# A change to a kernel

A Trainium2 kernel in raw Bass. Each change is traced through the code before it is run; then its result is given, and at the end why.

## The inputs

From the reference program:

~~~python
kernel_name = 'mk_macaron_d2_jaxref_r8_bc55f7'
~~~

The reference program's inputs, by name, type and shape:

~~~text
L0_attn_x: float32 [8, 512, 128]
L0_attn_Wq: float32 [1024, 128]
L0_attn_Wk: float32 [1024, 128]
L0_attn_Wv: float32 [1024, 128]
L0_attn_Wo: float32 [128, 1024]
L0_attn_bo: float32 [128]
L0_ffn_w_gate: float32 [352, 128]
L0_ffn_w_up: float32 [352, 128]
L0_ffn_w_down: float32 [128, 352]
L1_attn_w_qkv: float32 [6, 128, 384]
L1_attn_w_out: float32 [6, 128, 128]
L1_attn_b_out: float32 [6, 128]
L1_attn_gamma: float32 [6, 128]
L1_attn_beta: float32 [6, 128]
L1_ffn_Wg: float32 [8, 128]
L1_ffn_W1: float32 [8, 256, 128]
L1_ffn_W2: float32 [8, 256, 128]
L1_ffn_W3: float32 [8, 128, 256]
~~~

## The kernel

This version passes the check below. Parts that the changes do not touch are left out, as marked.

~~~python
from contextlib import ExitStack
import concourse.bass as bass
from concourse import mybir
F32 = mybir.dt.float32
I32 = mybir.dt.int32
F16 = mybir.dt.float16
ALU = mybir.AluOpType
ACT = mybir.ActivationFunctionType
AX = mybir.AxisListType
ds = bass.ds
P = 128
NB = 8
TPB = 4
SEQ = TPB * P
NT = NB * TPB
HEADS, DH = 16, 64
PAIRS = HEADS // 2
UPP = 2 * TPB
INTER = 352
INTER_PAD = 384
BLK = 16
E = 8
EH = 256
DEPTH = 6
LN_EPS = 1e-5
SM_EPS = 1e-10
W_ATTN = 64.0
W_MOE = 256.0
EXP_MASK = 0x7F800000
RSQRT_SEED = float(0x5F3759DF)
ROUND_TO_HALF = 1.5 * 2.0 ** 22
class Chain:
    def __init__(self, eng, sem, base=0):
        self.eng, self.sem, self.base, self.n = eng, sem, base, 0
# ... lines 35 to 38 left out
LN_LINKS = 15
FP4_LINKS = 8
def ln_stats(nc, ch, src, w, summed=False):
# ... lines 42 to 76 left out
        last = p.tensor_tensor(y, y, s, ALU.mult)
        ch.link(last)
def ln_apply(nc, src, dst, w, first=0):
    for t in range(src.shape[1]):
        c = slice(first + t, first + t + 1)
        last = nc.vector.tensor_scalar(dst[:, t, :], src[:, t, :], w["mean"][:, c], w["rstd"][:, c], ALU.subtract, ALU.mult)
    return last
def layer_norm(nc, ch, src, dst, w):
    ln_stats(nc, ch, src, w)
    ch.link(ln_apply(nc, src, dst, w))
# ... lines 87 to 93 left out
    ch.link(nc.vector.tensor_reduce(amax, blk(src), AX.X, ALU.max, apply_absolute_value=True))
# ... lines 95 to 105 left out
def ln_scratch(sb, tag, n=TPB):
    return {"stats": sb(f"{tag}_stats", [P, n, 6]), **{x: sb(f"{tag}_{x}", [P, n]) for x in ("mean", "gap", "var", "rstd", "tmp")}}
class Scope:
    def __init__(self, nc, ctx, tag):
        self.nc, self.ctx, self.tag = nc, ctx, tag
    def sb(self, name, shape, dt=F32):
        return self.ctx.enter_context(self.nc.sbuf_tensor(f"{self.tag}_{name}", shape, dt))
    def bank(self, name, n=1):
        shape = [P, 512] if n == 1 else [P, n, 512]
        return self.ctx.enter_context(self.nc.psum_tensor(f"{self.tag}_{name}", shape, F32))
    def sem(self, name):
        return self.ctx.enter_context(self.nc.semaphore(f"{self.tag}_{name}"))
def load_stage(nc, mem, dram):
    with ExitStack() as ctx:
# ... lines 120 to 130 left out
        REST = INTER - 2 * P
        with nc.Block() as block:
            @block.sync
            def _(sp):
                sp.wait_ge(zeroed, 2)
                for i, name in enumerate(("w_gate", "w_up")):
                    dst = wgu[:, i * INTER_PAD:(i + 1) * INTER_PAD].rearrange("p (j k) -> p j k", k=P)
                    sp.dma_start(dst[:, 0:2, :], dram[name][0:2 * P, :].rearrange("(j p) k -> p j k", p=P)).then_inc(loaded, 16)
                    sp.dma_start(dst[0:REST, 2, :], dram[name][2 * P:INTER, :]).then_inc(loaded, 16)
                sp.dma_start(wd[:], dram["w_down"]).then_inc(loaded, 16)
                x_tiles = dram["x"].rearrange("b (q p) d -> p (b q) d", p=P)
                for b in range(NB):
                    sp.dma_start(mem["x"][:, b * TPB:(b + 1) * TPB, :], x_tiles[:, b * TPB:(b + 1) * TPB, :])\
                      .then_inc(mem["x_loaded"], 16)
                for i, name in enumerate(("wqT", "wkT", "wvT")):
                    sp.dma_start(mem["w_attn"][:, i, :], dram[name]).then_inc(mem["attn_w_loaded"], 16)
                sp.dma_start(mem["woT"][:], dram["woT"].rearrange("(g k) n -> k g n", k=P)).then_inc(mem["attn_w_loaded"], 16)
                sp.dma_start(mem["bo"][:], dram["bo"].to_broadcast([P, P])).then_inc(mem["attn_w_loaded"], 16)
            @block.scalar
            def _(act):
                act.wait_ge(loaded, 80)
                act.wait_ge(mem["x_loaded"], 16 * NB)
                act.dma_start(mem["w12T"][:, :, 0:EH], dram["w1T"]).then_inc(mem["moe_w_loaded"], 16)
                act.dma_start(mem["w12T"][:, :, EH:2 * EH], dram["w2T"]).then_inc(mem["moe_w_loaded"], 16)
                act.dma_start(mem["w3T"][:], dram["w3T"].rearrange("e (j p) d -> p e j d", p=P)).then_inc(mem["moe_w_loaded"], 16)
                act.dma_start(mem["wgT"][:], dram["wgT"]).then_inc(mem["moe_w_loaded"], 16)
                act.dma_start(mem["wqkv"][:], dram["w_qkv"].rearrange("l d n -> d l n")).then_inc(mem["l1_w_loaded"], 16)
                act.dma_start(mem["wv1T"][:], dram["wv1T"].rearrange("l c d -> c l d")).then_inc(mem["l1_w_loaded"], 16)
                act.dma_start(mem["wout"][:], dram["w_out"].rearrange("l c j -> c l j")).then_inc(mem["l1_w_loaded"], 16)
                act.dma_start(mem["gammaT"][:], dram["gammaT"]).then_inc(mem["l1_w_loaded"], 16)
                act.dma_start(mem["betaT"][:], dram["betaT"]).then_inc(mem["l1_w_loaded"], 16)
                act.dma_start(mem["boutb"][:], dram["b_out"].to_broadcast([P, DEPTH, P])).then_inc(mem["l1_w_loaded"], 16)
                act.wait_ge(turned, 3)
                nc.scalar.copy(mem["wguT"][:, 0:INTER], banks[0][:, 0:INTER])
                nc.scalar.copy(mem["wguT"][:, INTER:2 * INTER], banks[1][:, 0:INTER])
                nc.scalar.copy(mem["wdT"][:], banks[2][:, 0:INTER_PAD])
            @block.gpsimd
            def _(pool):
                ident = mem["ident"]
                nc.gpsimd.memset(ident[:], 0.0).then_inc(dq_done, 1)
                pool.wait_ge(dq_done, 1)
                nc.gpsimd.affine_select(out=ident[:], in_=ident[:], compare_op=ALU.not_equal, fill=1.0, base=0,
                                        pattern=[[-1, P]], channel_multiplier=1)
                nc.gpsimd.memset(dq_d[:, INTER:INTER_PAD], 0.0)
                pool.wait_ge(q_done, 1)
                fp4_rescale(nc, q_gu[:], sc_gu[:], dq_gu[:])
                pool.wait_ge(q_done, 2)
                fp4_rescale(nc, q_d[:], sc_d[:], dq_d[:, 0:INTER]).then_inc(dq_done, 1)
            @block.vector
            def _(dve):
                for i in range(2):
                    last = nc.vector.memset(wgu[96:P, i * INTER_PAD + 2 * P:(i + 1) * INTER_PAD], 0.0).then_inc(zeroed, 1)
                for e in range(E):
                    nc.vector.memset(mem["rank"][:, e:e + 1], float(E - e))
                dve.wait_ge(loaded, 80)
                ch = Chain(dve, chain)
                fp4_grid(nc, ch, wgu[:], q_gu[:], sc_gu[:], w)
                nc.vector.sem_inc(q_done, 1)
                fp4_grid(nc, ch, wd[:], q_d[:], sc_d[:], w)
                nc.vector.sem_inc(q_done, 1)
                dve.wait_ge(mem["x_loaded"], 16 * NB)
            @block.tensor
            def _(pe):
                pe.wait_ge(dq_done, 2)
                for i, src in enumerate((dq_gu[:, 0:INTER_PAD], dq_gu[:, INTER_PAD:], dq_d[:])):
                    for j in range(3):
                        last = nc.tensor.transpose(banks[i][:, j * P:(j + 1) * P], src[:, j * P:(j + 1) * P], mem["ident"][:])
                    last.then_inc(turned, 1)
def ffn_stage(nc, mem, tag):
    UT = 2
    UPG = 4
    GT = UT * UPG
    UNITS = NT // UT
    with ExitStack() as ctx:
# ... lines 205 to 224 left out
        GROUPS = NT // GT
        HALF = GT * P // 2
# ... lines 227 to 263 left out
            def _(pool):
                nc.gpsimd.memset(hq[0][:, :, INTER:INTER_PAD], 0.0).then_inc(padded, 1)
                nc.gpsimd.memset(hq[1][:, :, INTER:INTER_PAD], 0.0).then_inc(padded, 1)
                def x_part(g):
                    pool.wait_ge(xg_done, g + 1)
                    if g:
                        pool.wait_ge(x_turned, 2 * g)
                    fp4_rescale(nc, xg[:], xsc[:], xq[:]).then_inc(xq_done, 1)
                x_part(0)
                for n in range(UNITS):
                    i = n % 2
                    pool.wait_ge(hg_done, n + 1)
                    if n >= 2:
                        pool.wait_ge(h_turned, n - 1)
                    nc.gpsimd.tensor_tensor(
                        hq[i][:, :, 0:INTER].rearrange("p t (b k) -> p t b k", k=BLK),
                        hg[i][:].rearrange("p (t b k) -> p t b k", t=UT, k=BLK),
                        hsc[i][:].rearrange("p (t b) -> p t b", t=UT).unsqueeze(3)
                        .to_broadcast([P, UT, INTER // BLK, BLK]), ALU.mult).then_inc(hq_done, 1)
                    if n % UPG == 0 and n + UPG < UNITS:
                        x_part(n // UPG + 1)
            @block.scalar
            def _(act):
                def silu_gate(n):
                    act.wait_ge(gu_done, n + 1)
                    nc.scalar.activation(silu[:], gate[:, :, 0:INTER], ACT.Silu).then_inc(silu_done, 1)
                def h_out(n):
                    act.wait_ge(h_turned, n + 1)
                    nc.scalar.copy(hqT[n % 2][:], turn_h[:, :, 0:INTER_PAD]).then_inc(hqT_ready, 1)
                def x_out(g, k):
                    for j in range(2):
                        act.wait_ge(x_turned, 2 * g + j + 1)
                        nc.scalar.copy(xqT[k][:, j * HALF:(j + 1) * HALF], turn_x[:]).then_inc(xqT_ready, 1)
                x_out(0, 0)
                silu_gate(0)
                for n in range(UNITS):
                    if n + 1 < UNITS:
                        act.wait_ge(h_done, n + 1)
                        silu_gate(n + 1)
                    if n:
                        h_out(n - 1)
                    g = n // UPG
                    if n % UPG == 1 and g + 1 < GROUPS:
                        x_out(g + 1, (g + 1) % 2)
                h_out(UNITS - 1)
# ... lines 309 to 359 left out
def norm_stage(nc, mem, tag, gating, splits, w_loaded=None, late_splits=(), summed=False):
    with ExitStack() as ctx:
# ... lines 362 to 376 left out
        with nc.Block() as block:
            @block.vector
            def _(dve):
# ... lines 380 to 389 left out
                dve.wait_ge(l_out, NB)
                def pick(src, value, onehot):
                    ch.link(v.tensor_reduce(value[:], src[:], AX.X, ALU.max))
                    ch.link(v.tensor_tensor(onehot[:], src[:], bc(value[:]), ALU.is_equal))
# ... lines 394 to 409 left out
            def _(act):
                def weights_high(splits, first):
                    for src, hi, lo, scale in splits:
                        nc.scalar.mul(src, src, scale).then_inc(w_scaled, 1)
                    for i, (src, hi, lo, scale) in enumerate(splits):
                        act.wait_ge(w_scaled, first + i + 1)
                        nc.scalar.copy(hi, src).then_inc(w_hi, 1)
                if splits:
                    act.wait_ge(*w_loaded)
# ... lines 419 to 435 left out
            def _(pool):
                def weights_low(splits, first):
                    for i, (src, hi, lo, scale) in enumerate(splits):
                        pool.wait_ge(w_hi, first + i + 1)
                        nc.gpsimd.tensor_tensor(lo, src, hi, ALU.subtract)
                weights_low(splits, 0)
                nc.gpsimd.sem_inc(x_lo, 2)
                for b in range(NB):
                    cols = slice(b * SEQ, (b + 1) * SEQ)
                    pool.wait_ge(x_hi, b + 3)
                    nc.gpsimd.tensor_tensor(mem["xT"][:, 1, cols], xTb[b % 2][:], mem["xT"][:, 0, cols], ALU.subtract)\
                      .then_inc(x_lo, 1)
                weights_low(late_splits, len(splits))
            @block.tensor
            def _(pe):
                nc.tensor.sem_inc(t_done, 2)
                nc.tensor.sem_inc(x_hi, 2)
                if gating:
                    pe.wait_ge(mem["moe_w_loaded"], 64)
                for b in range(NB + 1):
                    if b < NB:
                        pe.wait_ge(xn_done, b + 1)
                        pe.wait_ge(x_hi, b + 1)
                        for t in range(TPB):
                            last = nc.tensor.transpose(turned[b % 2][:, t * P:(t + 1) * P], xn[b % 2][:, t, :], mem["ident"][:])
                        last.then_inc(t_done, 1)
                    if gating and b:
                        k = (b - 1) % 2
                        pe.wait_ge(x_hi, b + 2)
                        if b > 2:
                            pe.wait_ge(l_out, b - 2)
                        for t in range(TPB):
                            last = nc.tensor.matmul(logit_bank[k][:, t * E:(t + 1) * E], xTb[k][:, t * P:(t + 1) * P],
                                                    mem["wgT"][:], start=True, stop=True)
                        last.then_inc(l_done, 1)
def attn_stage(nc, mem, tag):
    with ExitStack() as ctx:
        s = Scope(nc, ctx, tag)
        PAIRS_ALL = NB * PAIRS
        RING = 3
        SHRINK = 64.0
        SCALES = (DH ** -0.5 / W_ATTN / 4.0, 1.0 / W_ATTN / 16.0)
        both = [s.sb(f"both{i}", [P, 2, 2, SEQ], F16) for i in range(RING)]
        kh = [s.sb(f"kh{i}", [P, 2, SEQ], F16) for i in range(RING)]
        kl = [s.sb(f"kl{i}", [P, 2, SEQ], F16) for i in range(RING)]
        part = [s.sb(f"part_{n}", [P, 2, SEQ], F16) for n in "qk"]
        vv = [s.sb(f"v{i}", [P, TPB, P]) for i in range(4)]
        pT = [s.sb(f"pT{i}", [P, 2, TPB, SEQ]) for i in range(2)]
        psum = [mem["w_attn"][:, i, :].rearrange("p (h q) -> p h q", h=2) for i in range(2)]
        total, rinv = mem["w_attn"][:, 2, 0:SEQ], mem["w_attn"][:, 2, SEQ:2 * SEQ]
        nmax = [s.sb(f"nmax{i}", [P, P], F16) for i in range(2)]
        ident16 = s.sb("ident16", [P, P], F16)
        mrow = [s.sb(f"mrow{i}", [TPB, P], F16) for i in range(2)]
        oT = [s.sb(f"oT{i}", [P, SEQ]) for i in range(2)]
        ones = s.sb("ones", [P, DH])
        score = [s.bank(f"score{i}") for i in range(2)]
        turned = [s.bank(f"turned{i}") for i in range(2)]
        pv, sums, proj, out = (s.bank(n) for n in ("pv", "sums", "proj", "out"))
# ... lines 494 to 496 left out
             "set_up", "proj_done", "hi_done", "lo_done", "v_out", "s_done", "s_read", "t_done", "exp_done", "chain",
             "added", "sums_done", "total_done", "rinv_done", "pv_done", "o_done", "out_done", "biased", "x_added", "m_done",
             "m_out"))
        s_in = [s.sem(f"s_in{i}") for i in range(RING)]
        t_in = [s.sem(f"t_in{i}") for i in range(RING)]
        m_in = [s.sem(f"m_in{i}") for i in range(2)]
        S_DMAS, T_DMAS = 8, 2
        halves = (slice(0, DH), slice(DH, P))
        live = lambda g: 0 <= g < PAIRS_ALL
        PERIODS = range(-2, PAIRS_ALL + 2)
        M_ALL = 2 * PAIRS_ALL
        with nc.Block() as block:
            @block.sync
            def _(sp):
                def to_rows(g, which, part_i):
                    src = part[which]
                    k = g % RING
                    for head in range(2):
                        rows = src[halves[head], part_i, :]
                        if which == 0 and part_i == 0:
                            sp.dma_start(both[k][0:DH, :, head, :], rows.unsqueeze(1).to_broadcast([DH, 2, SEQ])).then_inc(s_in[k], 16)
                        elif which == 0:
                            sp.dma_start(both[k][DH:P, 0, head, :], rows).then_inc(s_in[k], 16)
                        elif part_i == 0:
                            sp.dma_start(kh[k][0:DH, head, :], rows).then_inc(s_in[k], 16)
                            sp.dma_start(kh[k][DH:P, head, :], rows).then_inc(s_in[k], 16)
                        else:
                            sp.dma_start(kl[k][0:DH, head, :], rows).then_inc(t_in[k], 16)
                def max_row(g, head):
                    sp.wait_ge(m_out, 2 * g + head + 1)
                    sp.dma_start(both[g % RING][DH:DH + 1, 1, head, :].rearrange("o (t q) -> o t q", q=P), mrow[head][:])\
                      .then_inc(m_in[head], 16)
                sp.wait_ge(set_up, RING + 3)
                for g in PERIODS:
                    if live(g):
                        max_row(g, 1)
                    if live(g + 2):
                        if g + 2 >= RING:
                            sp.wait_ge(t_done, 8 * (g + 3 - RING))
                        sp.wait_ge(hi_done, 2 * (g + 2) + 1)
                        to_rows(g + 2, 0, 0)
                        sp.wait_ge(lo_done, 2 * (g + 2) + 1)
                        to_rows(g + 2, 0, 1)
                        sp.wait_ge(hi_done, 2 * (g + 2) + 2)
                        to_rows(g + 2, 1, 0)
                        sp.wait_ge(lo_done, 2 * (g + 2) + 2)
                        to_rows(g + 2, 1, 1)
                    if live(g + 1):
                        max_row(g + 1, 0)
            @block.gpsimd
            def _(pool):
                links = 0
                for g in range(PAIRS_ALL):
                    for head in range(2):
                        if g >= 2:
                            pool.wait_ge(sums_done, g - 1)
                        acc = psum[g % 2][:, head, :]
                        pool.wait_ge(exp_done, 8 * g + 4 * head + 2)
                        nc.gpsimd.tensor_tensor(acc, pT[g % 2][:, head, 0, :], pT[g % 2][:, head, 1, :], ALU.add).then_inc(chain, 1)
                        links += 1
                        pool.wait_ge(chain, links)
                        pool.wait_ge(exp_done, 8 * g + 4 * head + 3)
                        nc.gpsimd.tensor_tensor(acc, acc, pT[g % 2][:, head, 2, :], ALU.add).then_inc(chain, 1)
                        links += 1
                        pool.wait_ge(chain, links)
                        pool.wait_ge(exp_done, 8 * g + 4 * head + 4)
                        nc.gpsimd.tensor_tensor(acc, acc, pT[g % 2][:, head, 3, :], ALU.add).then_inc(added, 1)
                    if g % PAIRS == 3:
                        xt = mem["x"][:, g // PAIRS * TPB:(g // PAIRS + 1) * TPB, :]
                        nc.gpsimd.tensor_tensor(xt, xt, mem["bo"][:].unsqueeze(1).to_broadcast([P, TPB, P]), ALU.add)\
                          .then_inc(biased, 1)
            @block.vector
            def _(dve):
                def neg_max(g, i):
                    head, qt = divmod(i, TPB)
                    dve.wait_ge(s_done, UPP * g + i + 1)
                    nc.vector.tensor_reduce(nmax[head][:, qt:qt + 1], score[i % 2][:], AX.X, ALU.max, negate=True)\
                      .then_inc(s_read, 1)
                def max_row(g, head):
                    dve.wait_ge(m_done, 2 * g + head + 1)
                    if g:
                        dve.wait_ge(m_in[head], 16 * g)
                    nc.vector.tensor_copy(mrow[head][:], sums[0:TPB, 0:P]).then_inc(m_out, 1)
                def low(g, which):
                    dve.wait_ge(hi_done, 2 * g + 1 + which)
                    scale = SCALES[which]
                    pair = part[which]
                    nc.vector.scalar_tensor_tensor(out=pair[:, 1, :], in0=proj[:], scalar=scale, in1=pair[:, 0, :], op0=ALU.mult,
                                                   op1=ALU.subtract).then_inc(lo_done, 1)
                def inv_total(g):
                    dve.wait_ge(total_done, g + 1)
                    nc.vector.reciprocal(rinv, total).then_inc(rinv_done, 1)
                def normalise(g):
                    dve.wait_ge(pv_done, g + 1)
                    dve.wait_ge(rinv_done, g + 1)
                    if g >= 2:
                        dve.wait_ge(out_done, g - 1)
                    nc.vector.tensor_tensor(oT[g % 2][:], pv[:], rinv, ALU.mult).then_inc(o_done, 1)
                def add_x(b):
                    dve.wait_ge(out_done, (b + 1) * PAIRS)
                    dve.wait_ge(biased, b + 1)
                    xt = mem["x"][:, b * TPB:(b + 1) * TPB, :]
                    nc.vector.tensor_tensor(xt, out[:].rearrange("p (t d) -> p t d", d=P), xt, ALU.add).then_inc(x_added, 1)
                nc.vector.memset(nmax[0][:], 0.0)
                nc.vector.memset(nmax[1][:], 0.0)
                nc.vector.tensor_copy(ident16[:], mem["ident"][:]).then_inc(set_up, 1)
                for i in range(RING):
                    nc.vector.memset(both[i][DH:P, 1, :, :], 0.0)
                    nc.vector.memset(kl[i][DH:P, :, :], 0.0).then_inc(set_up, 1)
                nc.vector.memset(ones[:], 1.0).then_inc(set_up, 1)
                dve.wait_ge(set_up, RING + 2)
                for i in range(RING):
                    last = nc.vector.memset(kl[i][DH:DH + 1, :, :], 1.0)
                last.then_inc(set_up, 1)
                for g in PERIODS:
                    if live(g + 1):
                        neg_max(g + 1, 0)
                        neg_max(g + 1, 1)
                    if live(g):
                        max_row(g, 1)
                    if live(g + 1):
                        neg_max(g + 1, 2)
                        neg_max(g + 1, 3)
                    if live(g + 2):
                        low(g + 2, 0)
                        low(g + 2, 1)
                    if live(g - 1):
                        inv_total(g - 1)
                    if live(g + 1):
                        max_row(g + 1, 0)
                        neg_max(g + 1, 4)
                        neg_max(g + 1, 5)
                    if live(g - 1):
                        normalise(g - 1)
                    if live(g + 1):
                        neg_max(g + 1, 6)
                        neg_max(g + 1, 7)
                    if live(g - 2) and (g - 2) % PAIRS == PAIRS - 1:
                        add_x((g - 2) // PAIRS)
            @block.scalar
            def _(act):
                def high(g, which):
                    act.wait_ge(proj_done, 3 * g + 1 + which)
                    if g:
                        act.wait_ge(s_in[(g - 1) % RING], 16 * S_DMAS * ((g - 1) // RING + 1))
                        act.wait_ge(t_in[(g - 1) % RING], 16 * T_DMAS * ((g - 1) // RING + 1))
                    scale = SCALES[which]
                    nc.scalar.mul(part[which][:, 0, :], proj[:], scale).then_inc(hi_done, 1)
                def values_in(g):
                    act.wait_ge(proj_done, 3 * g + 3)
                    if g >= 4:
                        act.wait_ge(pv_done, g - 3)
                    nc.scalar.mul(vv[g % 4][:].rearrange("p t d -> p (t d)"), proj[:], 1.0 / W_ATTN).then_inc(v_out, 1)
                def exp(g, i):
                    head, kt = divmod(i, TPB)
                    act.wait_ge(t_done, 8 * g + i + 1)
                    if i == 0 and g >= 2:
                        act.wait_ge(pv_done, g - 1)
                        act.wait_ge(added, 2 * (g - 1))
                    nc.scalar.activation(pT[g % 2][:, head, kt, :], turned[i % 2][:], ACT.Exp, scale=SHRINK)\
                      .then_inc(exp_done, 1)
                def total_out(g):
                    act.wait_ge(sums_done, g + 1)
                    if g:
                        act.wait_ge(rinv_done, g)
                    nc.scalar.activation(total, sums[:], ACT.Copy, bias=SM_EPS).then_inc(total_done, 1)
                for g in PERIODS:
                    if live(g):
                        exp(g, 0)
                        exp(g, 1)
                        exp(g, 2)
                    if live(g + 2):
                        high(g + 2, 0)
                    if live(g):
                        exp(g, 3)
                    if live(g + 2):
                        high(g + 2, 1)
                    if live(g - 1):
                        total_out(g - 1)
                    if live(g):
                        for i in range(4, 7):
                            exp(g, i)
                    if live(g + 2):
                        values_in(g + 2)
                    if live(g):
                        exp(g, 7)
            @block.tensor
            def _(pe):
                XY = [(0, 0), (0, 1), (1, 0)]
                def scores(g, i):
                    head, qt = divmod(i, TPB)
                    use = UPP * g + i
                    k = g % RING
                    if i == 0:
                        pe.wait_ge(s_in[k], 16 * S_DMAS * (g // RING + 1))
                    if use >= 2:
                        pe.wait_ge(s_read, use - 1)
                    nc.tensor.matmul(score[i % 2][:], both[k][:, 0, head, qt * P:(qt + 1) * P], kh[k][:, head, :], start=True,
                                     stop=True).then_inc(s_done, 1)
                def max_turned(g, head):
                    pe.wait_ge(s_read, UPP * g + (head + 1) * TPB)
                    if 2 * g + head:
                        pe.wait_ge(m_out, 2 * g + head)
                    if g >= 2:
                        pe.wait_ge(total_done, g - 1)
                    nc.tensor.matmul(sums[:, 0:P], nmax[head][:], ident16[:], start=True, stop=True).then_inc(m_done, 1)
                def scores_turned(g, i):
                    head, kt = divmod(i, TPB)
                    k = g % RING
                    tile = slice(kt * P, (kt + 1) * P)
                    if i == 0:
                        pe.wait_ge(t_in[k], 16 * T_DMAS * (g // RING + 1))
                    if kt == 0:
                        pe.wait_ge(m_in[head], 16 * (g + 1))
                    n = 8 * g + i
                    if n >= 2:
                        pe.wait_ge(exp_done, n - 1)
                    nc.tensor.matmul(turned[i % 2][:], kh[k][:, head, tile], both[k][:, 0, head, :], start=True, stop=False)
                    nc.tensor.matmul(turned[i % 2][:], kl[k][:, head, tile], both[k][:, 1, head, :], start=False, stop=True)\
                      .then_inc(t_done, 1)
                def project(g, which):
                    b, pair = divmod(g, PAIRS)
                    cols = slice(pair * P, (pair + 1) * P)
                    w = mem["w_attn16"][:, which]
                    x = lambda part_i, first, n: mem["xT"][:, part_i, b * SEQ + first:b * SEQ + first + n]
                    if which == 0 and g:
                        pe.wait_ge(v_out, g)
                    elif which == 1:
                        pe.wait_ge(lo_done, 2 * g + 1)
                    elif which == 2:
                        pe.wait_ge(lo_done, 2 * g + 2)
                    if which < 2:
                        for i, (w_part, x_part) in enumerate(XY):
                            last = nc.tensor.matmul(proj[:], w[:, w_part, cols], x(x_part, 0, SEQ), start=(i == 0), stop=(i == 2))
                    else:
                        for t in range(TPB):
                            for i, (x_part, w_part) in enumerate(XY):
                                last = nc.tensor.matmul(proj[:, t * P:(t + 1) * P], x(x_part, t * P, P), w[:, w_part, cols],
                                                        start=(i == 0), stop=(i == 2))
                    last.then_inc(proj_done, 1)
                def values(g):
                    pe.wait_ge(added, 2 * (g + 1))
                    if g:
                        pe.wait_ge(total_done, g)
                    pe.wait_ge(m_out, min(2 * g + 4, M_ALL))
                    for head in range(2):
                        last = nc.tensor.matmul(sums[halves[head], :], ones[:], psum[g % 2][:, head, :], start=True, stop=True)
                    last.then_inc(sums_done, 1)
                    pe.wait_ge(v_out, g + 1)
                    if g:
                        pe.wait_ge(o_done, g)
                    for kt in range(TPB):
                        for head in range(2):
                            last = nc.tensor.matmul(pv[halves[head], :], vv[g % 4][:, kt, halves[head]], pT[g % 2][:, head, kt, :],
                                                    start=(kt == 0), stop=(kt == TPB - 1))
                    last.then_inc(pv_done, 1)
                def output(g):
                    pair = g % PAIRS
                    pe.wait_ge(o_done, g + 1)
                    if pair == 0 and g:
                        pe.wait_ge(x_added, g // PAIRS)
                    for t in range(TPB):
                        tile = slice(t * P, (t + 1) * P)
                        last = nc.tensor.matmul(out[:, tile], oT[g % 2][:, tile], mem["woT"][:, pair, :],
                                                start=(pair == 0 and t == 0), stop=(pair == PAIRS - 1), skip_group_check=True)
                    last.then_inc(out_done, 1)
                pe.wait_ge(set_up, RING + 3)
                for g in PERIODS:
                    for i in range(UPP):
                        if live(g + 1):
                            scores(g + 1, i)
                        if live(g):
                            scores_turned(g, i)
                        if i == 1 and live(g):
                            max_turned(g, 1)
                        if i == 2 and live(g + 2):
                            project(g + 2, 0)
                        if i == 3:
                            if live(g + 2):
                                project(g + 2, 1)
                            if live(g - 2):
                                output(g - 2)
                            if live(g - 1):
                                values(g - 1)
                            if live(g + 1):
                                max_turned(g + 1, 0)
                        if i == 6 and live(g + 2):
                            project(g + 2, 2)
def moe_stage(nc, mem, tag, out=None, sums=False):
    with ExitStack() as ctx:
        s = Scope(nc, ctx, tag)
# ... lines 788 to 795 left out
        LOOK = 3
        HALVES = EH // P
        UNITS = E * HALVES
        with nc.Block() as block:
            @block.sync
            def _(sp):
                if out is None:
                    return
                stored = mem["stored"]
                for b in range(NB):
                    sp.wait_ge(added, 2 + E * (b + 1))
                    sp.dma_start(out[:, b * TPB:(b + 1) * TPB, :], mem["x"][:, b * TPB:(b + 1) * TPB, :]).then_inc(stored, 16)
            @block.vector
            def _(dve):
                def gated(n, u):
                    dve.wait_ge(silu_done, n + 1)
                    nc.vector.tensor_tensor(gT[u % 4][:], silu[u % 2][:], h2[u % 2][:], ALU.mult).then_inc(g_done, 1)
# ... lines 813 to 835 left out
            def _(act):
                def silu_half(n, u):
                    act.wait_ge(hid_done, n + 1)
                    nc.scalar.activation(silu[u % 2][:], h1[u % 2][:], ACT.Silu, scale=1.0 / W_MOE).then_inc(silu_done, 1)
                def high(n, u):
                    act.wait_ge(g_done, n + 1)
                    nc.scalar.copy(g16[u % 4][:, 0, :], gT[u % 4][:]).then_inc(high_done, 1)
                silu_half(0, 0)
                silu_half(1, 1)
                high(0, 0)
                silu_half(2, 2)
                high(1, 1)
                with act.Fori(0, NB) as b:
                    for u in range(UNITS):
                        silu_half(b * UNITS + u + LOOK, u + LOOK)
                        high(b * UNITS + u + 2, u + 2)
            @block.gpsimd
            def _(pool):
                def low(n, u):
                    pool.wait_ge(high_done, n + 1)
                    nc.gpsimd.sem_inc(pool_turn, 1)
                    nc.gpsimd.tensor_tensor(g16[u % 4][:, 1, :], gT[u % 4][:], g16[u % 4][:, 0, :], ALU.subtract).then_inc(low_done, 1)
                low(0, 0)
                low(1, 1)
                with pool.Fori(0, NB) as b:
                    for u in range(UNITS):
                        low(b * UNITS + u + 2, u + 2)
# ... lines 863 to 891 left out
def linear_attn_stage(nc, mem, tag):
    with ExitStack() as ctx:
        s_ = Scope(nc, ctx, tag)
        STEPS = DEPTH * NB
# ... lines 896 to 914 left out
        live = lambda s: 0 <= s < STEPS
        batch = lambda s: slice((s % NB) * TPB, (s % NB + 1) * TPB)
        SLOTS = range(-1, STEPS + 5)
        tiles = [slice(t * P, (t + 1) * P) for t in range(TPB)]
        with nc.Block() as block:
            @block.vector
            def _(dve):
# ... lines 922 to 939 left out
                for s in SLOTS:
# ... lines 941 to 944 left out
                    if live(s - 4):
                        dve.wait_ge(o_done, s - 3)
                        dve.wait_ge(biased, s - 3)
                        yb = ya[:, batch(s - 4), :]
# ... lines 949 to 972 left out
            def _(pool):
                pool.wait_ge(mem["l1_w_loaded"], 16 * 6)
                ch = Chain(pool, pool_chain)
                def pair_rstd(s):
                    pool.wait_ge(stats_done, s // 2 + 1)
                    ln_rstd_on_pool(nc, ch, lnw[s // 2 % 2])
                    nc.gpsimd.sem_inc(rstd_done, 1)
                pair_rstd(0)
                for s in range(STEPS):
                    pool.wait_ge(xn_done, s + 1)
                    yb = ya[:, batch(s), :]
                    if s >= STEPS - NB:
                        ch.link(nc.gpsimd.tensor_tensor(yb, yb, mem["x"][:, batch(s), :], ALU.add))
                    nc.gpsimd.tensor_tensor(yb, yb, mem["boutb"][:, s // NB, :].unsqueeze(1).to_broadcast([P, TPB, P]), ALU.add)\
                      .then_inc(biased, 1)
                    if s % 2 == 0 and live(s + 2):
                        pair_rstd(s + 2)
# ... lines 990 to 1074 left out
        def _(sp):
            for name, loads in (("attn_w_loaded", 5), ("moe_w_loaded", 4), ("l1_w_loaded", 6), ("stored", NB)):
                sp.wait_ge(mem[name], 16 * loads)
# ... lines 1078 to 1080 left out
        def _(sp):
            for b in range(NB):
                sp.dma_start(out[:, b * TPB:(b + 1) * TPB, :], mem["x"][:, b * TPB:(b + 1) * TPB, :]).then_inc(mem["stored"], 16)
# ... lines 1084 to 1087 left out
        mem = {
            "x": s.sb("x", [P, NT, P]), "xT": s.sb("xT", [P, 2, NT * P], F16), "ident": s.sb("ident", [P, P]),
            "rank": s.sb("rank", [P, E]), "x_stats": s.sb("x_stats", [P, NT, 6]),
            "wguT": s.sb("wguT", [P, 2 * INTER]), "wdT": s.sb("wdT", [P, INTER_PAD]),
            "w_attn": s.sb("w_attn", [P, 3, HEADS * DH]), "w_attn16": s.sb("w_attn16", [P, 3, 2, HEADS * DH], F16),
            "woT": s.sb("woT", [P, PAIRS, P]), "bo": s.sb("bo", [P, P]),
# ... lines 1094 to 1118 left out
STAGES = ("load", "ffn0", "norm0", "attn", "ffn1", "norm1", "moe0", "lin", "norm2", "moe1", "finish")
# ... lines 1120 to 1133 left out
def kernel(**inputs):
# ... lines 1135 to 1138 left out
    dram = {n: nc.dram_tensor(f"in_{n}", a.shape, mybir.dt.from_np(a.dtype), kind="ExternalInput").ap()
            for n, a in arrays.items()}
    out = nc.dram_tensor("out_x", arrays["x"].shape, F32, kind="ExternalOutput").ap()
# ... lines 1142 to 1145 left out
~~~

## The check

Each version is built for the chip and then run in the instruction-level simulator with its race detector on. The run must end, and the outputs must be finite and agree with the reference within bounds. A version can fail by a data race, a semaphore race, a deadlock, NaN or inf, wrong values, a read of memory that it has not written, or a refusal by the build. The simulator fills memory that was never written with NaN and refuses most reads of bytes that still belong to an earlier tile. The race detector takes semaphore waits and drains, with what follows from them, as order. Queue order serves between TensorE's matmuls and transposes, except in the row-tile case below; on another engine it does not order a compute instruction's write after an earlier compute instruction's read, whatever the distance. It also counts as data races, when nothing orders them, two engines on one PSUM bank and 32-partition quadrant, reads included; two matmuls from different row tiles of one tiling mode into one bank and quadrant; and two Pool instructions in which different Q7 cores both read or both write the same 16 partitions, the cores being counted from each operand's start partition. A wait on an engine's compute instruction covers its earlier compute instructions. Most reads of SBUF or PSUM bytes last written under another tensor's name are refused, padding included.

## Change 1, to the kernel above

~~~diff
--- before.py
+++ after.py
@@ -478,15 +478,15 @@
         both = [s.sb(f"both{i}", [P, 2, 2, SEQ], F16) for i in range(RING)]
         kh = [s.sb(f"kh{i}", [P, 2, SEQ], F16) for i in range(RING)]
         kl = [s.sb(f"kl{i}", [P, 2, SEQ], F16) for i in range(RING)]
-        part = [s.sb(f"part_{n}", [P, 2, SEQ], F16) for n in "qk"]
-        vv = [s.sb(f"v{i}", [P, TPB, P]) for i in range(4)]
+        part = [[s.sb(f"part_{n}{i}", [P, 2, SEQ], F16) for n in "qk"] for i in range(2)]
+        vv = [s.sb(f"v{i}", [P, TPB, P]) for i in range(3)]
         pT = [s.sb(f"pT{i}", [P, 2, TPB, SEQ]) for i in range(2)]
         psum = [mem["w_attn"][:, i, :].rearrange("p (h q) -> p h q", h=2) for i in range(2)]
         total, rinv = mem["w_attn"][:, 2, 0:SEQ], mem["w_attn"][:, 2, SEQ:2 * SEQ]
-        nmax = [s.sb(f"nmax{i}", [P, P], F16) for i in range(2)]
+        nmax = s.sb("nmax", [P, P], F16)
         ident16 = s.sb("ident16", [P, P], F16)
-        mrow = [s.sb(f"mrow{i}", [TPB, P], F16) for i in range(2)]
-        oT = [s.sb(f"oT{i}", [P, SEQ]) for i in range(2)]
+        mrow = s.sb("mrow", [UPP, P], F16)
+        oT = s.sb("oT", [P, SEQ])
         ones = s.sb("ones", [P, DH])
         score = [s.bank(f"score{i}") for i in range(2)]
         turned = [s.bank(f"turned{i}") for i in range(2)]
@@ -497,39 +497,36 @@
              "set_up", "proj_done", "hi_done", "lo_done", "v_out", "s_done", "s_read", "t_done", "exp_done", "chain",
              "added", "sums_done", "total_done", "rinv_done", "pv_done", "o_done", "out_done", "biased", "x_added", "m_done",
              "m_out"))
-        s_in = [s.sem(f"s_in{i}") for i in range(RING)]
         t_in = [s.sem(f"t_in{i}") for i in range(RING)]
-        m_in = [s.sem(f"m_in{i}") for i in range(2)]
-        S_DMAS, T_DMAS = 8, 2
+        m_in = s.sem("m_in")
+        T_DMAS = 10
         halves = (slice(0, DH), slice(DH, P))
         live = lambda g: 0 <= g < PAIRS_ALL
         PERIODS = range(-2, PAIRS_ALL + 2)
-        M_ALL = 2 * PAIRS_ALL
         with nc.Block() as block:
             @block.sync
             def _(sp):
                 def to_rows(g, which, part_i):
-                    src = part[which]
+                    src = part[g % 2][which]
                     k = g % RING
                     for head in range(2):
                         rows = src[halves[head], part_i, :]
                         if which == 0 and part_i == 0:
-                            sp.dma_start(both[k][0:DH, :, head, :], rows.unsqueeze(1).to_broadcast([DH, 2, SEQ])).then_inc(s_in[k], 16)
+                            sp.dma_start(both[k][0:DH, :, head, :], rows.unsqueeze(1).to_broadcast([DH, 2, SEQ])).then_inc(t_in[k], 16)
                         elif which == 0:
-                            sp.dma_start(both[k][DH:P, 0, head, :], rows).then_inc(s_in[k], 16)
+                            sp.dma_start(both[k][DH:P, 0, head, :], rows).then_inc(t_in[k], 16)
                         elif part_i == 0:
-                            sp.dma_start(kh[k][0:DH, head, :], rows).then_inc(s_in[k], 16)
-                            sp.dma_start(kh[k][DH:P, head, :], rows).then_inc(s_in[k], 16)
+                            sp.dma_start(kh[k][0:DH, head, :], rows).then_inc(t_in[k], 16)
+                            sp.dma_start(kh[k][DH:P, head, :], rows).then_inc(t_in[k], 16)
                         else:
                             sp.dma_start(kl[k][0:DH, head, :], rows).then_inc(t_in[k], 16)
-                def max_row(g, head):
-                    sp.wait_ge(m_out, 2 * g + head + 1)
-                    sp.dma_start(both[g % RING][DH:DH + 1, 1, head, :].rearrange("o (t q) -> o t q", q=P), mrow[head][:])\
-                      .then_inc(m_in[head], 16)
+                def max_row(g):
+                    sp.wait_ge(m_out, g + 1)
+                    for head in range(2):
+                        sp.dma_start(both[g % RING][DH:DH + 1, 1, head, :].rearrange("o (t q) -> o t q", q=P),
+                                     mrow[head * TPB:(head + 1) * TPB, :]).then_inc(m_in, 16)
                 sp.wait_ge(set_up, RING + 3)
                 for g in PERIODS:
-                    if live(g):
-                        max_row(g, 1)
                     if live(g + 2):
                         if g + 2 >= RING:
                             sp.wait_ge(t_done, 8 * (g + 3 - RING))
@@ -539,10 +536,11 @@
                         to_rows(g + 2, 0, 1)
                         sp.wait_ge(hi_done, 2 * (g + 2) + 2)
                         to_rows(g + 2, 1, 0)
+                    if live(g + 1):
+                        max_row(g + 1)
+                    if live(g + 2):
                         sp.wait_ge(lo_done, 2 * (g + 2) + 2)
                         to_rows(g + 2, 1, 1)
-                    if live(g + 1):
-                        max_row(g + 1, 0)
             @block.gpsimd
             def _(pool):
                 links = 0
@@ -568,19 +566,19 @@
             @block.vector
             def _(dve):
                 def neg_max(g, i):
-                    head, qt = divmod(i, TPB)
+                    qt, head = divmod(i, 2)
+                    col = head * TPB + qt
                     dve.wait_ge(s_done, UPP * g + i + 1)
-                    nc.vector.tensor_reduce(nmax[head][:, qt:qt + 1], score[i % 2][:], AX.X, ALU.max, negate=True)\
-                      .then_inc(s_read, 1)
-                def max_row(g, head):
-                    dve.wait_ge(m_done, 2 * g + head + 1)
+                    nc.vector.tensor_reduce(nmax[:, col:col + 1], score[head][:], AX.X, ALU.max, negate=True).then_inc(s_read, 1)
+                def max_row(g):
+                    dve.wait_ge(m_done, g + 1)
                     if g:
-                        dve.wait_ge(m_in[head], 16 * g)
-                    nc.vector.tensor_copy(mrow[head][:], sums[0:TPB, 0:P]).then_inc(m_out, 1)
+                        dve.wait_ge(m_in, 32 * g)
+                    nc.vector.tensor_copy(mrow[:], sums[0:UPP, 0:P]).then_inc(m_out, 1)
                 def low(g, which):
                     dve.wait_ge(hi_done, 2 * g + 1 + which)
                     scale = SCALES[which]
-                    pair = part[which]
+                    pair = part[g % 2][which]
                     nc.vector.scalar_tensor_tensor(out=pair[:, 1, :], in0=proj[:], scalar=scale, in1=pair[:, 0, :], op0=ALU.mult,
                                                    op1=ALU.subtract).then_inc(lo_done, 1)
                 def inv_total(g):
@@ -589,16 +587,15 @@
                 def normalise(g):
                     dve.wait_ge(pv_done, g + 1)
                     dve.wait_ge(rinv_done, g + 1)
-                    if g >= 2:
-                        dve.wait_ge(out_done, g - 1)
-                    nc.vector.tensor_tensor(oT[g % 2][:], pv[:], rinv, ALU.mult).then_inc(o_done, 1)
+                    if g:
+                        dve.wait_ge(out_done, g)
+                    nc.vector.tensor_tensor(oT[:], pv[:], rinv, ALU.mult).then_inc(o_done, 1)
                 def add_x(b):
                     dve.wait_ge(out_done, (b + 1) * PAIRS)
                     dve.wait_ge(biased, b + 1)
                     xt = mem["x"][:, b * TPB:(b + 1) * TPB, :]
                     nc.vector.tensor_tensor(xt, out[:].rearrange("p (t d) -> p t d", d=P), xt, ALU.add).then_inc(x_added, 1)
-                nc.vector.memset(nmax[0][:], 0.0)
-                nc.vector.memset(nmax[1][:], 0.0)
+                nc.vector.memset(nmax[:], 0.0)
                 nc.vector.tensor_copy(ident16[:], mem["ident"][:]).then_inc(set_up, 1)
                 for i in range(RING):
                     nc.vector.memset(both[i][DH:P, 1, :, :], 0.0)
@@ -612,41 +609,39 @@
                     if live(g + 1):
                         neg_max(g + 1, 0)
                         neg_max(g + 1, 1)
-                    if live(g):
-                        max_row(g, 1)
+                    if live(g - 2):
+                        normalise(g - 2)
                     if live(g + 1):
                         neg_max(g + 1, 2)
                         neg_max(g + 1, 3)
                     if live(g + 2):
                         low(g + 2, 0)
+                    if live(g + 1):
+                        neg_max(g + 1, 4)
+                        neg_max(g + 1, 5)
+                        neg_max(g + 1, 6)
+                        neg_max(g + 1, 7)
+                        max_row(g + 1)
+                    if live(g + 2):
                         low(g + 2, 1)
                     if live(g - 1):
                         inv_total(g - 1)
-                    if live(g + 1):
-                        max_row(g + 1, 0)
-                        neg_max(g + 1, 4)
-                        neg_max(g + 1, 5)
-                    if live(g - 1):
-                        normalise(g - 1)
-                    if live(g + 1):
-                        neg_max(g + 1, 6)
-                        neg_max(g + 1, 7)
                     if live(g - 2) and (g - 2) % PAIRS == PAIRS - 1:
                         add_x((g - 2) // PAIRS)
             @block.scalar
             def _(act):
                 def high(g, which):
                     act.wait_ge(proj_done, 3 * g + 1 + which)
-                    if g:
-                        act.wait_ge(s_in[(g - 1) % RING], 16 * S_DMAS * ((g - 1) // RING + 1))
-                        act.wait_ge(t_in[(g - 1) % RING], 16 * T_DMAS * ((g - 1) // RING + 1))
+                    if g >= 2:
+                        act.wait_ge(s_done, UPP * (g - 1))
+                        act.wait_ge(t_in[(g - 2) % RING], 16 * T_DMAS * ((g - 2) // RING + 1))
                     scale = SCALES[which]
-                    nc.scalar.mul(part[which][:, 0, :], proj[:], scale).then_inc(hi_done, 1)
+                    nc.scalar.mul(part[g % 2][which][:, 0, :], proj[:], scale).then_inc(hi_done, 1)
                 def values_in(g):
                     act.wait_ge(proj_done, 3 * g + 3)
-                    if g >= 4:
-                        act.wait_ge(pv_done, g - 3)
-                    nc.scalar.mul(vv[g % 4][:].rearrange("p t d -> p (t d)"), proj[:], 1.0 / W_ATTN).then_inc(v_out, 1)
+                    if g >= 3:
+                        act.wait_ge(pv_done, g - 2)
+                    nc.scalar.mul(vv[g % 3][:].rearrange("p t d -> p (t d)"), proj[:], 1.0 / W_ATTN).then_inc(v_out, 1)
                 def exp(g, i):
                     head, kt = divmod(i, TPB)
                     act.wait_ge(t_done, 8 * g + i + 1)
@@ -664,50 +659,51 @@
                     if live(g):
                         exp(g, 0)
                         exp(g, 1)
-                        exp(g, 2)
                     if live(g + 2):
                         high(g + 2, 0)
                     if live(g):
+                        exp(g, 2)
                         exp(g, 3)
+                        exp(g, 4)
+                        exp(g, 5)
                     if live(g + 2):
                         high(g + 2, 1)
+                    if live(g):
+                        exp(g, 6)
+                        exp(g, 7)
                     if live(g - 1):
                         total_out(g - 1)
-                    if live(g):
-                        for i in range(4, 7):
-                            exp(g, i)
                     if live(g + 2):
                         values_in(g + 2)
-                    if live(g):
-                        exp(g, 7)
             @block.tensor
             def _(pe):
                 XY = [(0, 0), (0, 1), (1, 0)]
-                def scores(g, i):
-                    head, qt = divmod(i, TPB)
-                    use = UPP * g + i
-                    k = g % RING
-                    if i == 0:
-                        pe.wait_ge(s_in[k], 16 * S_DMAS * (g // RING + 1))
-                    if use >= 2:
-                        pe.wait_ge(s_read, use - 1)
-                    nc.tensor.matmul(score[i % 2][:], both[k][:, 0, head, qt * P:(qt + 1) * P], kh[k][:, head, :], start=True,
-                                     stop=True).then_inc(s_done, 1)
-                def max_turned(g, head):
-                    pe.wait_ge(s_read, UPP * g + (head + 1) * TPB)
-                    if 2 * g + head:
-                        pe.wait_ge(m_out, 2 * g + head)
-                    if g >= 2:
-                        pe.wait_ge(total_done, g - 1)
-                    nc.tensor.matmul(sums[:, 0:P], nmax[head][:], ident16[:], start=True, stop=True).then_inc(m_done, 1)
+                def scores(g, qt):
+                    if g and qt == 0:
+                        pe.wait_ge(s_read, UPP * g)
+                    elif qt:
+                        pe.wait_ge(s_read, UPP * g + 2 * qt)
+                    if qt == 0:
+                        pe.wait_ge(lo_done, 2 * g + 2)
+                    q, k = part[g % 2]
+                    for head in range(2):
+                        nc.tensor.matmul(score[head][:], q[halves[head], 0, qt * P:(qt + 1) * P], k[halves[head], 0, :],
+                                         start=True, stop=True).then_inc(s_done, 1)
+                def max_turned(g):
+                    pe.wait_ge(s_read, UPP * (g + 1))
+                    if g:
+                        pe.wait_ge(m_out, g)
+                    if g >= 3:
+                        pe.wait_ge(total_done, g - 2)
+                    nc.tensor.matmul(sums[:, 0:P], nmax[:], ident16[:], start=True, stop=True).then_inc(m_done, 1)
                 def scores_turned(g, i):
                     head, kt = divmod(i, TPB)
                     k = g % RING
                     tile = slice(kt * P, (kt + 1) * P)
                     if i == 0:
                         pe.wait_ge(t_in[k], 16 * T_DMAS * (g // RING + 1))
-                    if kt == 0:
-                        pe.wait_ge(m_in[head], 16 * (g + 1))
+                    if i == 0:
+                        pe.wait_ge(m_in, 32 * (g + 1))
                     n = 8 * g + i
                     if n >= 2:
                         pe.wait_ge(exp_done, n - 1)
@@ -738,7 +734,7 @@
                     pe.wait_ge(added, 2 * (g + 1))
                     if g:
                         pe.wait_ge(total_done, g)
-                    pe.wait_ge(m_out, min(2 * g + 4, M_ALL))
+                    pe.wait_ge(m_out, min(g + 3, PAIRS_ALL))
                     for head in range(2):
                         last = nc.tensor.matmul(sums[halves[head], :], ones[:], psum[g % 2][:, head, :], start=True, stop=True)
                     last.then_inc(sums_done, 1)
@@ -747,7 +743,7 @@
                         pe.wait_ge(o_done, g)
                     for kt in range(TPB):
                         for head in range(2):
-                            last = nc.tensor.matmul(pv[halves[head], :], vv[g % 4][:, kt, halves[head]], pT[g % 2][:, head, kt, :],
+                            last = nc.tensor.matmul(pv[halves[head], :], vv[g % 3][:, kt, halves[head]], pT[g % 2][:, head, kt, :],
                                                     start=(kt == 0), stop=(kt == TPB - 1))
                     last.then_inc(pv_done, 1)
                 def output(g):
@@ -757,31 +753,28 @@
                         pe.wait_ge(x_added, g // PAIRS)
                     for t in range(TPB):
                         tile = slice(t * P, (t + 1) * P)
-                        last = nc.tensor.matmul(out[:, tile], oT[g % 2][:, tile], mem["woT"][:, pair, :],
+                        last = nc.tensor.matmul(out[:, tile], oT[:, tile], mem["woT"][:, pair, :],
                                                 start=(pair == 0 and t == 0), stop=(pair == PAIRS - 1), skip_group_check=True)
                     last.then_inc(out_done, 1)
                 pe.wait_ge(set_up, RING + 3)
                 for g in PERIODS:
                     for i in range(UPP):
-                        if live(g + 1):
-                            scores(g + 1, i)
+                        if i % 2 == 0 and live(g + 1):
+                            scores(g + 1, i // 2)
                         if live(g):
                             scores_turned(g, i)
-                        if i == 1 and live(g):
-                            max_turned(g, 1)
-                        if i == 2 and live(g + 2):
+                        if i == 1 and live(g + 2):
                             project(g + 2, 0)
-                        if i == 3:
-                            if live(g + 2):
-                                project(g + 2, 1)
-                            if live(g - 2):
-                                output(g - 2)
-                            if live(g - 1):
-                                values(g - 1)
-                            if live(g + 1):
-                                max_turned(g + 1, 0)
-                        if i == 6 and live(g + 2):
-                            project(g + 2, 2)
+                        if i == 5 and live(g + 2):
+                            project(g + 2, 1)
+                    if live(g + 1):
+                        max_turned(g + 1)
+                    if live(g - 2):
+                        output(g - 2)
+                    if live(g - 1):
+                        values(g - 1)
+                    if live(g + 2):
+                        project(g + 2, 2)
 def moe_stage(nc, mem, tag, out=None, sums=False):
     with ExitStack() as ctx:
         s = Scope(nc, ctx, tag)
~~~

### Trace

1. The diff in order.
   - Allocations: `part` becomes two generations of q/k, `vv` has 3 slots, and `nmax`, `mrow` ([8,128]) and `oT` are single.
   - Semaphores: `s_in` goes, `m_in` is one semaphore, `T_DMAS` = 10, `M_ALL` goes.
   - SP: `to_rows` reads `part[g % 2]` and increments only `t_in`. One `max_row` per pair sits before the low-k rows.
   - DVE: `neg_max` has new indices, there is one `max_row`, `normalise` moves a period later, and `low` calls are spread out.
   - ACT: `high` has new waits, `values_in` uses 3 slots, order changes.
   - PE: `scores` reads `part` directly with 64-row operands. `max_turned`, `values`, `output` and `project` move.

2. Space. Each `part` tensor is 2*512*2 = 2048 bytes per partition, so two more add 4096. `vv` gives back 2048, `oT` 2048, `nmax` 256, `mrow` 256. The stage shrinks by 512 bytes. PSUM stays at 8 banks.

3. DMA counts. Per pair: q high 2, q low 2, k high 4, k low 2, total 10 = `T_DMAS`. Pair 0 brings `t_in[0]` to 160, and pair 3 to 320 = 16*10*(3//3+1). Pair g+3 is issued after `t_done` >= 8*(g+1), which follows PE's wait on the full count of pair g, so increments do not mix. `m_in`: two DMAs per pair give 32*(g+1). The DMAs of g+1 follow `m_out` g+2, before which DVE waits for `m_in` 32*(g+1). No mixing there either.

4. Does `scores` read finished halves? `pe.wait_ge(lo_done, 2 * g + 2)` follows DVE's wait on `hi_done` for both q and k, so both ACT writes are finished. Only index 0 is read. Operands are fp16 on partitions 0-63 and 64-127 on both sides, 128 partitions out, 512 fp32 per bank. Row starts 0 and 64 are allowed positions.

5. Row tiles. Head 0 writes only `score[0]` and head 1 only `score[1]`, so two row tiles never share a bank. Could head 1's `s_done` increment satisfy the wait meant for head 0? The Trainium skill's TensorE page says matmuls start and end in program order, concurrent row tiles included, so increment 8g+2qt+1 is head 0's. How the detector counts increments across row tiles remains a small risk.

6. Score reuse. qt=0 waits `s_read` >= 8g, qt=1 >= 8g+2, qt=3 >= 8g+6. Each follows both reads of the previous pair of banks. DVE order is i = 2*qt+head, the same as PE's, and `score[head]` matches.

7. The max layout. `col = head*4 + qt` fills columns 0-7. The matmul with identity puts column r on row r. `mrow[0:4]` and `mrow[4:8]` are the four query tiles of each head, matching the `(t q)` destination. The other columns are zero from the memset. `neg_max` of the next pair writes `nmax` after `max_row(g)` waited on `m_done` g+1, so the matmul has read it.

8. Reuse of `part[G % 2]`. `high(G)` waits `s_done` >= 8*(G-1), which is all scores through G-2, and `t_in` of pair G-2 in full. For G=2 these are 8 and 160; for G=63, 496 and, for pair 61 in slot 1, 160*21. `low` follows through `hi_done`. Both of these readers are covered.

9. `both`, `kh`, `kl` ring. SP in period g waits `t_done` >= 8g before filling pair g+2, so pair g-1 in the same slot is finished. `max_row(g+1)` writes row 64, index 1; its previous reader, pair g-2, was covered by the wait in period g-1. The broadcast touches rows 0-63 only.

10. The `sums` bank. PE order in period g is `max_turned(g+1)`, `output(g-2)`, `values(g-1)`. `max_turned(G)` overwrites `values(G-3)`, needing `total_done` >= G-2, as coded for G>=3. It overwrites `max_turned(G-1)` after `m_out` >= G. `values(v)` follows `max_turned(v+2)`, needing `m_out` >= v+3, as coded and capped at 64. DVE's row read and ACT's total read are therefore separated as well.

11. `rinv` on DVE. `normalise(g-2)` reads it, then `inv_total(g-1)` in the same period overwrites it; queue order alone does not suffice. Chain: `normalise(g-2)` increments `o_done` to g-1, `output(g-2)` waits on it, `values(g-1)` is later on PE and increments `sums_done`, ACT's `total_out` waits for that, and `inv_total` waits on `total_done`. The write comes after the read.

12. `oT`, `pv` and `vv`. `normalise(G)` waits `out_done` >= G, which is output G-1. `pv` is rewritten after `o_done` g. `values_in(G)` waits `pv_done` >= G-2, which is values G-3, the last user of slot G%3. G=3 waits for 1, correct.

13. Deadlock, middle period g.
    - PE i=0: scores(g+1,0) needs `low(g+1,1)` from period g-1; scores_turned(g,0) needs `max_row(g)` issued by SP in g-1.
    - i=1: `project(g+2,0)` needs `values_in(g+1)`, at the end of ACT period g-1, whose source project(g+1,2) is at PE's end of g-1.
    - `high(g+2,0)` needs exps 0 and 1 first; DVE's `low(g+2,0)` needs scores 0-3 first. Both are available before i=5, where `project(g+2,1)` waits for it.
    - scores(g+1,3) at i=6 needs neg_max 4,5, after `low(g+2,0)`: available.
    - At the end, `max_turned` needs neg_max 6,7. `output(g-2)` needs `normalise(g-2)`, early in the same DVE period, which needs values(g-2), output(g-3) and `inv_total(g-2)`, all in period g-1.
    - `values(g-1)` needs `max_row(g+1)`, which needs only `max_turned(g+1)` and old DMAs. `project(g+2,2)` needs `low(g+2,1)`, after `max_row(g+1)`. `total_out(g-1)` needs `values(g-1)`, issued earlier than that project.
    - SP's `max_row(g+1)` precedes low k rows that are needed only in period g+2. No cycle.

14. Ends. Period -2 runs project(0,0), (0,1), (0,2) with no unmet wait. Period 65 runs `normalise(63)`, `output(63)` and `add_x(7)`, with `out_done` 64. For a batch change, `output(8)` in period 10 waits `x_added` 1, which `add_x(0)` gives in period 9.

15. Values. The max now comes from high halves only. It is a shift of the softmax that appears in numerator and total alike, except for the tiny `SM_EPS`. The exponent inputs in `scores_turned` keep all three products. An fp16-sized error in the shift, times 64 after shrink, cannot cause overflow at ordinary score sizes.

16. Weighing: no fault was found. The riskiest new access is the row-tiled `scores` reading `part`, closed by `lo_done` before it, `s_done` in `high` after it, and separate banks per row tile. The remaining doubt is increment order across row tiles and the tight `rinv` chain of step 11. The forecast is a pass.

Verdict before the run: it passes the check (chance of passing: 84 in 100).

### Result

The version passed the check. It also gave the right result on a Trainium2 chip.

## Why change 1 passed

A near version deadlocked:

~~~text
DeadlockException: Deadlock detected!
simulate(): machine quiescent with 8 timeline(s) still parked — deadlock:
  Core 0: PE waits for ACT, ACT waits for PE.
  The program has branches, so an instruction said to be still to come may never run.
  Core 0: PE is stuck at I-7965 (Matmult, kernel.py:698): at_total_done (Sem145) is 0 and must be >= 1. ACT I-5827 (Activation, kernel.py:657) would add 1, but ACT is stuck at it; 63 more instructions would add to it.
[cut]
~~~

From that version to this one:

~~~diff
--- before.py
+++ after.py
@@ -694,6 +694,6 @@
                     if g:
                         pe.wait_ge(m_out, g)
-                    if g >= 2:
-                        pe.wait_ge(total_done, g - 1)
+                    if g >= 3:
+                        pe.wait_ge(total_done, g - 2)
                     nc.tensor.matmul(sums[:, 0:P], nmax[:], ident16[:], start=True, stop=True).then_inc(m_done, 1)
                 def scores_turned(g, i):
~~~

The weak place is the shared bank `sums`. In each PE period p the order is `max_turned(p+1)`, `output(p-2)`, `values(p-1)`, so `max_turned(G)` comes just before `values(G-2)`. Its last predecessor in the bank is `values(G-3)`, issued one period earlier, and the fitting wait is `if g >= 3: pe.wait_ge(total_done, g - 2)`. It is met once `total_out(G-3)` has read the bank, and needs nothing that PE issues later.

The near version waits for `total_done` >= g - 1 from g = 2. For G = 2 that asks for 1, which only `total_out(0)` gives. That function first waits for `sums_done` >= 1, an increment of `values(0)`, which stands behind `max_turned(2)` on PE. The message shows this: PE is stuck at a Matmult because total_done is 0 and must be >= 1, and the ACT Activation that would add 1 is stuck too. The message does not name ACT's semaphore; by the code it is `sums_done`.

The looser wait is still sufficient: `total_out(G-3)` has read the bank before `max_turned(G)` rewrites it, and `values(v)` holds `pe.wait_ge(m_out, min(g + 3, PAIRS_ALL))`, so the row read is finished before `values(v)` rewrites the bank. The deciding rule comes from the code, confirmed by the message: an in-order queue must not wait for something that depends on its own later instruction.

The trace in hindsight. The forecast was right. Step 10 decided it: it fixed the PE order and took `values(G-3)` as the earlier user, needing `total_done` >= G-2. The numbers in the steps recount correctly.

Step 13 is incomplete where the near version broke. It says "`max_turned` needs neg_max 6,7" and leaves out the `total_done` and `m_out` terms. For `max_turned(g+1)` the former is g-1, given by `total_out(g-2)` after `values(g-2)` of period g-1, so no cycle arises.

The result settles the doubts of steps 5 and 16 about increments across row tiles and the `rinv` chain for this version. No deciding step rested on left-out lines.

To carry over. When a software-pipelined kernel moves a producer and a consumer of one PSUM bank within an in-order queue, recompute each wait count from the new issue order, and check both that it covers the previous user and that its increment does not depend on an instruction later in the same queue.
